# A change to a kernel

A Trainium2 kernel in raw Bass. Each change is traced through the code before it is run; then its result is given, and at the end why.

## The reference

~~~python
import numpy as np
import jax
import jax.numpy as jnp
def _softmax(x, axis=-1):
    return jax.nn.softmax(x, axis=axis)
def _gelu(x):
    return jax.nn.gelu(x, approximate=True)
def _silu(x):
    return jax.nn.silu(x)
def _sigmoid(x):
    return jax.nn.sigmoid(x)
def _layernorm(x, axis=-1, eps=1e-05):
    m = jnp.mean(x, axis=axis, keepdims=True)
    v = jnp.var(x, axis=axis, keepdims=True)
    return (x - m) / jnp.sqrt(v + eps)
def _scatter_add(tgt, idx, src, axis=0):
    return tgt.at[idx].add(src)
def _segment_sum(src, seg, n):
    return jax.ops.segment_sum(src, seg, n)
kernel_name = 'mk_prb_d1_jaxref_r4_77c99b'
def setup_inputs(seed: int=0):
    np.random.seed(seed)
    _w = jnp.asarray
    def _L0_attn_setup():
        import jax, jax.numpy as jnp
        import numpy as np
        B, N, D = (2, 512, 256)
        H, WS = (16, 128)
        DH = D // H
        HALF = WS // 2
        key = jax.random.key(seed)
        ks = jax.random.split(key, 5)
        return {'x': jax.random.normal(ks[0], (B, N, D), dtype=jnp.float32), 'Wqkv': jax.random.normal(ks[1], (D, 3 * D), dtype=jnp.float32) * 0.02, 'bqkv': jax.random.normal(ks[2], (3 * D,), dtype=jnp.float32) * 0.02, 'Wout': jax.random.normal(ks[3], (D, D), dtype=jnp.float32) * 0.02, 'bout': jax.random.normal(ks[4], (D,), dtype=jnp.float32) * 0.02}
    _L0_attn_in = _L0_attn_setup()
    def _L0_ffn_setup():
        import jax, jax.numpy as jnp
        import numpy as np
        NEG_INF = -1e+30
        def _moe_forward(x, router_w, router_b, w1, b1, w2, b2, top_k=2):
            B, S, D = x.shape
            E = router_w.shape[1]
            logits = jnp.einsum('bsd,de->bse', x, router_w) + router_b
            top_vals, top_idx = jax.lax.top_k(logits, top_k)
            keep = jax.nn.one_hot(top_idx, E, dtype=logits.dtype).sum(-2) > 0
            sparse_logits = jnp.where(keep, logits, NEG_INF)
            gating = jax.nn.softmax(sparse_logits, axis=-1)
            xf = x.reshape(-1, D)
            gf = gating.reshape(-1, E)
            h = jax.nn.relu(jnp.einsum('td,edh->eth', xf, w1) + b1[:, None, :])
            y = jnp.einsum('eth,ehd->etd', h, w2) + b2[:, None, :]
            out = jnp.einsum('etd,te->td', y, gf)
            return out.reshape(B, S, D)
        key = jax.random.key(seed)
        ks = jax.random.split(key, 5)
        B, S, D, E, H = (2, 512, 256, 8, 1024)
        scale = 0.02
        return {'x': jax.random.normal(ks[0], (B, S, D), dtype=jnp.float32), 'router_w': jax.random.normal(ks[1], (D, E), dtype=jnp.float32) * scale, 'router_b': jnp.zeros((E,), dtype=jnp.float32), 'w1': jax.random.normal(ks[2], (E, D, H), dtype=jnp.float32) * scale, 'b1': jnp.zeros((E, H), dtype=jnp.float32), 'w2': jax.random.normal(ks[3], (E, H, D), dtype=jnp.float32) * scale, 'b2': jnp.zeros((E, D), dtype=jnp.float32)}
    _L0_ffn_in = _L0_ffn_setup()
    _d = {'L0_attn_x': _L0_attn_in['x'], 'L0_attn_Wqkv': _L0_attn_in['Wqkv'], 'L0_attn_bqkv': _L0_attn_in['bqkv'], 'L0_attn_Wout': _L0_attn_in['Wout'], 'L0_attn_bout': _L0_attn_in['bout'], 'L0_ffn_router_w': _L0_ffn_in['router_w'], 'L0_ffn_router_b': _L0_ffn_in['router_b'], 'L0_ffn_w1': _L0_ffn_in['w1'], 'L0_ffn_b1': _L0_ffn_in['b1'], 'L0_ffn_w2': _L0_ffn_in['w2'], 'L0_ffn_b2': _L0_ffn_in['b2']}
    _x0 = _d['L0_attn_x']
    _d['L0_attn_x'] = jax.random.normal(jax.random.fold_in(jax.random.key(seed), 1), (8, 512, 256), dtype=_x0.dtype)
    del _x0
    return _d
def reference(L0_attn_x, L0_attn_Wqkv, L0_attn_bqkv, L0_attn_Wout, L0_attn_bout, L0_ffn_router_w, L0_ffn_router_b, L0_ffn_w1, L0_ffn_b1, L0_ffn_w2, L0_ffn_b2):
    def _L0_attn_ref(x, Wqkv, bqkv, Wout, bout):
        import jax, jax.numpy as jnp
        import numpy as np
        B, N, D = (2, 512, 256)
        H, WS = (16, 128)
        DH = D // H
        HALF = WS // 2
        b, n, d = x.shape
        scale = DH ** (-0.5)
        qkv = x @ Wqkv + bqkv
        q, k, v = jnp.split(qkv, 3, axis=-1)
        def heads(t):
            return t.reshape(b, n, H, DH).transpose(0, 2, 1, 3)
        q, k, v = (heads(q), heads(k), heads(v))
        scores = jnp.einsum('bhid,bhjd->bhij', q, k) * scale
        idx = jnp.arange(n)
        band = jnp.abs(idx[:, None] - idx[None, :]) <= HALF
        neg = jnp.asarray(jnp.finfo(scores.dtype).min, scores.dtype)
        scores = jnp.where(band[None, None], scores, neg)
        attn = jax.nn.softmax(scores, axis=-1)
        out = jnp.einsum('bhij,bhjd->bhid', attn, v)
        out = out.transpose(0, 2, 1, 3).reshape(b, n, d)
        return out @ Wout + bout
    def _L0_ffn_ref(x, router_w, router_b, w1, b1, w2, b2):
        import jax, jax.numpy as jnp
        import numpy as np
        NEG_INF = -1e+30
        def _moe_forward(x, router_w, router_b, w1, b1, w2, b2, top_k=2):
            B, S, D = x.shape
            E = router_w.shape[1]
            logits = jnp.einsum('bsd,de->bse', x, router_w) + router_b
            top_vals, top_idx = jax.lax.top_k(logits, top_k)
            keep = jax.nn.one_hot(top_idx, E, dtype=logits.dtype).sum(-2) > 0
            sparse_logits = jnp.where(keep, logits, NEG_INF)
            gating = jax.nn.softmax(sparse_logits, axis=-1)
            xf = x.reshape(-1, D)
            gf = gating.reshape(-1, E)
            h = jax.nn.relu(jnp.einsum('td,edh->eth', xf, w1) + b1[:, None, :])
            y = jnp.einsum('eth,ehd->etd', h, w2) + b2[:, None, :]
            out = jnp.einsum('etd,te->td', y, gf)
            return out.reshape(B, S, D)
        return _moe_forward(x, router_w, router_b, w1, b1, w2, b2, top_k=2)
    x = L0_attn_x
    xn = _layernorm(x, axis=-1)
    x = x + _L0_attn_ref(xn, L0_attn_Wqkv, L0_attn_bqkv, L0_attn_Wout, L0_attn_bout) + _L0_ffn_ref(xn, L0_ffn_router_w, L0_ffn_router_b, L0_ffn_w1, L0_ffn_b1, L0_ffn_w2, L0_ffn_b2)
    return x
_drawn_inputs = setup_inputs
def setup_inputs(seed=0):
    import zlib
    import numpy as np
    out = dict(_drawn_inputs(seed))
    spreads = {'L0_ffn_router_b': (0.0, 0.303), 'L0_ffn_b1': (0.0, 0.537), 'L0_ffn_b2': (0.0, 0.1)}
    factors = {'L0_attn_Wqkv': 6.085, 'L0_attn_bqkv': 7.665, 'L0_attn_Wout': 5.009, 'L0_attn_bout': 2.933}
    for name, (base, spread) in spreads.items():
        noise = np.random.default_rng([zlib.crc32(name.encode()), seed]).standard_normal(out[name].shape)
        drawn = base * np.exp(spread * noise) if base else spread * noise
        out[name] = jnp.asarray(drawn.astype(out[name].dtype))
    for name, factor in factors.items():
        out[name] = (out[name] * factor).astype(out[name].dtype)
    return out
~~~

## The kernel

This version passes the check below. Parts that the changes do not touch are left out, as marked.

~~~python
import math
from contextlib import ExitStack
import concourse.bass as bass
from concourse import mybir
from concourse.alu_op_type import AluOpType as ALU
F32 = mybir.dt.float32
F32R = mybir.dt.float32r
I32 = mybir.dt.int32
U32 = mybir.dt.uint32
ACT = mybir.ActivationFunctionType
AX = mybir.AxisListType.X
P = 128
B, N, D = 8, 512, 256
T = B * N
H, DH = 16, 16
HALF = 64
E, F = 8, 1024
DC = D // P
FC = F // P
TB = N // P
NT = T // P
HC = P // DH
# ... lines 23 to 26 left out
SLOTS = STEPS * ROWS
HT = SLOTS // P
EPS = 1e-5
GP = 2
# ... lines 31 to 33 left out
QW = N + HALF
SENT = -(-2 * NT // (B - 2))
LAST_SENT = 2 * NT - SENT * (B - 3)
QK_SPLIT = 4 * 2 * DC * N
SCALE = -DH ** -0.5
FAR = 3.0e38
ds = bass.ds
# ... lines 41 to 45 left out
        self.w1, self.b1_cols, self.w2, self.b2 = (inputs[n] for n in ("w1", "b1_cols", "w2", "b2"))
START = 1
def start(eng, sems):
    for sem in sems:
        eng.sem_inc(sem, START)
def load_stack(sp, g, b, n):
# ... lines 52 to 54 left out
    for h in range(2):
        for at, q, k in ((0, g.hi_rows, g.hi_rows), (1, g.hi_rows, g.lo_rows), (2, g.lo_rows, g.hi_rows)):
            rows = slice(h * HALF + at * DH, h * HALF + (at + 1) * DH)
# ... lines 58 to 63 left out
def norm_project(nc, g):
    with ExitStack() as ctx:
        def sb(name, shape, dt=F32):
            return ctx.enter_context(nc.sbuf_tensor(name, shape, dt))
        by = {"sp": [], "pool": [], "v": [], "act": [], "pe": []}
        def sem(name, engine):
            by[engine].append(ctx.enter_context(nc.semaphore(name)))
            return by[engine][-1]
        ps = ctx.enter_context(nc.psum_tensor("ps_project", [P, 8, 512], F32))
# ... lines 73 to 116 left out
        s_qkstore = g.s_qkstore
# ... lines 118 to 120 left out
        bank_t, bank_qk, bank_v = (0, 1), (2, 3), 4
        qk_hi = g.pool[:, 0:2 * 2 * DC * N].rearrange("p (r m n) -> p r m n", r=2, m=2 * DC)
        qk_lo = g.pool[:, 2 * 2 * DC * N:4 * 2 * DC * N].rearrange("p (r m n) -> p r m n", r=2, m=2 * DC)
        x_rows = g.x.rearrange("b (t p) d -> b p t d", p=P)
# ... lines 125 to 136 left out
        with nc.Block() as block:
            @block.sync
            def _(sp):
# ... lines 140 to 159 left out
                def batch(b, par):
                    for half in range(2):
                        m = slice(half * DC, (half + 1) * DC)
                        sp.wait_ge(s_qklo, 4 * b + DC * half + DC + QK0)
                        sp.sem_inc(g.tick, 1)
                        for split, of in ((g.hi_dram, qk_hi), (g.lo_dram, qk_lo)):
                            sp.dma_start(split[ds(b, 1), m].rearrange("b m p n -> (b p) m n"),
                                         of[:, par, m]).then_inc(s_qkstore[par], 16)
                        if half == 0 and more(b, 1):
                            sp.wait_ge(s_xn, b + 2 + START)
                            sp.sem_inc(g.tick, 1)
                            if more(b, 3):
                                sp.wait_ge(s_x, 16 * b + 48 + START)
                                sp.sem_inc(g.tick, 1)
                                load(b + 3, 1 - par)
                            sp.wait_ge(s_xnout, 16 * b + 16 + START)
                            sp.sem_inc(g.tick, 1)
                            store_xn(b + 1, 1 - par)
# ... lines 178 to 232 left out
            def _(v):
# ... lines 234 to 282 left out
                def batch(b, par):
                    for m in range(2 * DC):
                        if m == DC + 1 and more(b, 1):
                            lo_of_tokens(b + 1, 1 - par)
                        v.wait_ge(s_qkhi, 4 * b + m + 1 + START)
                        v.scalar_tensor_tensor(out=qk_lo[:, par, m].bitcast(F32R), in0=ps[:, bank_qk[m % 2], :],
                                               scalar=b_s[:, m:m + 1], in1=qk_hi[:, par, m],
                                               op0=ALU.add, op1=ALU.subtract).then_inc(s_qklo, 1)
                        if m == 0 and more(b, 1):
                            inverse_root(b + 1)
                        if m == 1 and more(b, 2):
                            statistics(b + 2, par)
                        if m >= DC:
                            n = m - DC
                            v.wait_ge(s_vhi, 2 * b + n + 1 + START)
                            v.tensor_tensor(g.v_of(b, 1, 2 * n).bitcast(F32R), v_tiles(n),
                                            g.v_of(b, 0, 2 * n), ALU.subtract).then_inc(s_vlo, 1)
                    lg_ps = ps[:, bank_v:bank_v + TB, D:D + 2 * E]
                    v.tensor_tensor(lg[:], lg_ps[:, :, E:2 * E],
                                    rb[:].unsqueeze(1).to_broadcast([P, TB, E]), ALU.add
                                    ).then_inc(s_lglo, 1)
                    v.wait_ge(s_lglo, b + 1 + START)
                    v.tensor_tensor(g.logits[:, ds(b * TB, TB), :], lg_ps[:, :, 0:E], lg[:], ALU.add
                                    ).then_inc(s_lgout, 1)
                each_batch(v, batch)
                v.wait_ge(s_lgout, B + START)
            @block.scalar
            def _(act):
# ... lines 311 to 314 left out
                def hi_of_tokens(b, ring):
                    for c in range(DC):
                        act.wait_ge(s_tr, 2 * b + c + 1 + START)
                        act.activation(xt_hi[:, ring, c], ps[:, bank_t[c], :], ACT.Copy).then_inc(s_hi, 1)
                def norm(b, ring, fresh=False):
                    act.wait_ge(s_rstd, b + 1 + START)
                    if not fresh:
                        act.wait_ge(s_tr, 2 * b - 2 + START)
                        act.sem_inc(g.tick, 1)
# ... lines 324 to 338 left out
                def batch(b, par):
                    for m in range(2 * DC):
                        if m == DC + 1 and more(b, 1):
                            hi_of_tokens(b + 1, 1 - par)
                        act.wait_ge(s_qk, 4 * b + m + 1 + START)
                        if m == 0:
                            act.wait_ge(s_qkstore[par], 32 * (b - par) + START)
                            act.sem_inc(g.tick, 1)
                        act.activation(qk_hi[:, par, m].bitcast(F32R), ps[:, bank_qk[m % 2], :], ACT.Identity,
                                       bias=b_s[:, m:m + 1]).then_inc(s_qkhi, 1)
                        if m == 0 and more(b, 1):
                            variance_root(b + 1)
                        if m == 1 and more(b, 1):
                            norm(b + 1, 1 - par)
                        if m >= DC:
                            n = m - DC
                            act.wait_ge(s_v, 2 * b + n + 1 + START)
                            act.activation(g.v_of(b, 0, 2 * n).bitcast(F32R), v_tiles(n), ACT.Copy).then_inc(s_vhi, 1)
                each_batch(act, batch)
            @block.tensor
            def _(pe):
# ... lines 360 to 370 left out
                def values(b, hi, lo, t):
                    n = 0
                    for c in range(DC):
                        for xx, w, end in ((hi, w_hi, WIDE), (hi, w_lo, 3 * D), (lo, w_hi, WIDE)):
                            ins = pe.matmul(ps[:, bank_v + t, 0:end - 2 * D], xx[:, c, t * P:(t + 1) * P],
                                            w[:, c, 2 * D:end], start=(n == 0), stop=(n == 5),
                                            skip_group_check=True)
# ... lines 378 to 380 left out
                def batch(b, par):
                    hi, lo = xt_hi[:, par], xt_lo[:, par]
                    pe.wait_ge(s_lo, 2 * b + 2 + START)
                    pe.sem_inc(g.tick, 1)
                    for m in range(2 * DC):
                        pe.wait_ge(s_qklo, 4 * b + m - 1 + QK0)
                        n = 0
                        for c in range(DC):
                            for w, xx in ((w_hi, hi), (w_hi, lo), (w_lo, hi)):
                                ins = pe.matmul(ps[:, bank_qk[m % 2], :], w[:, c, m * P:(m + 1) * P],
                                                xx[:, c, :], start=(n == 0), stop=(n == 5))
                                n += 1
                        ins.then_inc(s_qk, 1)
                        if m == 1:
                            pe.wait_ge(s_vlo, 2 * b + START)
                            pe.sem_inc(g.tick, 1)
                            pe.wait_ge(s_lgout, b + START)
                        if m in (1, 2):
                            values(b, hi, lo, m - 1)
                        if m == 2 and more(b, 1):
                            transpose_tokens(b + 1, 1 - par)
                    values(b, hi, lo, 2)
                    values(b, hi, lo, 3)
                each_batch(pe, batch)
def attend(nc, g):
    with ExitStack() as ctx:
        def sb(name, shape, dt=F32):
            return ctx.enter_context(nc.sbuf_tensor(name, shape, dt))
        by = {"sp": [], "pool": [], "v": [], "act": [], "pe": []}
        def sem(name, engine):
            by[engine].append(ctx.enter_context(nc.semaphore(name)))
            return by[engine][-1]
# ... lines 413 to 415 left out
        ps = ctx.enter_context(nc.psum_tensor("ps_attend", [P, 8, 512], F32))
        wo_hi = sb("wo_hi", [P, DC, D], F32R)
        wo_lo = sb("wo_lo", [P, DC, D], F32R)
        b_o = sb("b_o", [P, D])
# ... lines 420 to 434 left out
        part = sb("part", [P, 2, 2, NT])
# ... lines 436 to 443 left out
        xb = sb("xb", [P, TB, D])
        low = sb("low", [P, WT, TB])
        total = sb("total", [P, DC, TB, HC])
        inv_s = sb("inv_s", [P, TB, HC])
        inv = sb("inv", [P, TB, HC, DH])
        inv_t = sb("inv_t", [P, N])
        pt = sb("pt", [P, 2, 2, SPAN], F32R)
        a_hi = sb("a_hi", [P, DC, N], F32R)
        a_lo = sb("a_lo", [P, DC, N], F32R)
        entry = sb("entry_b", [P, SENT, 2])
        entry_at = sb("entry_at_b", [P, SENT], U32)
# ... lines 455 to 462 stand in the diff
        s_top = sem("s_top", "v")
        s_pick = sem("s_pick", "v")
        s_gap = sem("s_gap", "v")
        s_ratio = sem("s_ratio", "act")
# ... lines 467 to 469 left out
        s_vm = sem("s_vm", "pool")
# ... lines 471 to 478 left out
        s_invt = sem("s_invt", "pe")
        s_inv = sem("s_inv", "pool")
        s_invs = sem("s_invs", "act")
        s_a = sem("s_a", "v")
# ... lines 483 to 490 stand in the diff
        bank_s, bank_t, bank_o, bank_m = ((0, 1), (2, 3)), (4, 5), 6, 7
        heads = DC * HC
        x_rows = g.x.rearrange("b (t p) d -> b p t d", p=P)
        out_rows = g.out.rearrange("b (t p) d -> b p t d", p=P)
        def at_tile(i):
            return slice(W * i, W * i + (P if i == TB - 1 else W))
        def each_batch(eng, batch):
            batch(0, True, False)
            with eng.Fori(1, B - 1) as b:
                batch(b, False, False)
            batch(B - 1, False, True)
        with nc.Block() as block:
            @block.sync
            def _(sp):
                start(sp, by["sp"])
                sp.dma_start(wo_raw, g.Wout.rearrange("(c p) n -> p c n", p=P)).then_inc(s_in, 16)
                sp.dma_start(b_o[:], g.bout.partition_broadcast(P)).then_inc(s_in, 16)
                sp.dma_start(b_v[:], g.bqkv[2 * D:3 * D].rearrange("(c p) -> p c", p=P),
                             allow_slow_non_contiguous=True).then_inc(s_in, 16)
                def next_stack(b, n):
# ... lines 511 to 558 stand in the diff
                start(pool, by["pool"])
                def copy_entries(b, sent):
                    tiles = ds((b - 2) * SENT, sent)
                    pool.tensor_copy(entry[:, 0:sent], g.entry[:].rearrange("p t k w -> p (t k) w")[:, tiles, :]
# ... lines 563 to 566 left out
                    pool.sem_inc(g.tick, 1)
                def send(at):
                    pool.indirect_dma_start(
                        g.table_dram, bass.IndirectOffsetOnAxis(ap=entry_at[:, at:at + 1], axis=0),
                        entry[:, at, :], None, bounds_check=SLOTS - 1, oob_is_err=False).then_inc(s_sent, 16)
                def repeat_inverse(u):
# ... lines 573 to 583 stand in the diff
                    pool.sem_inc(g.tick, 1)
                    pool.tensor_tensor(a_lo[:, c], inv_t[:], a_hi[:, c].bitcast(F32), ALU.subtract).then_inc(s_alo, 1)
                def batch(b, first, last):
                    second = isinstance(b, int) and b == 1
                    for n in range(heads):
                        m, j, ring = heads * b + n, n % HC, n % 2
                        if not (first and n < 2):
                            pool.wait_ge(s_pv, m - 1 + START)
                            pool.sem_inc(g.tick, 1)
                        old = DH * ((j - 2) % HC)
                        pool.memset(v_m[:, ring, :, :, old:old + DH].rearrange("p h t d -> p (h t) d").bitcast(F32), 0.0)
                        pool.tensor_copy(v_m[:, ring, :, :, DH * j:DH * (j + 1)].rearrange("p h t d -> p (h t) d"),
                                         g.v_chunk(b, n // HC)[:, :, DH * j:DH * (j + 1)]
# ... lines 597 to 604 stand in the diff
                            sent = LAST_SENT if last else SENT
                            if n == 2:
                                copy_entries(b, sent)
                            if 2 <= n < 2 + sent:
                                send(n - 2)
# ... lines 610 to 630 stand in the diff
                def mask(b, k, half, fresh=False):
                    m, ring = heads * b + k, k % WT
                    if half == 0:
                        v.wait_ge(s_s, m + 1 + START)
                        if not fresh:
                            v.wait_ge(s_t, 2 * (m - WT + 1) + START)
                            v.sem_inc(g.tick, 1)
                    for i in (2 * half, 2 * half + 1):
                        cols = at_tile(i)
                        bank = bank_s[k % 2][i // 2]
                        ins = v.tensor_tensor_reduce(
                            out=wt[:, ring, cols], in0=ps[:, bank, cols.start % 512:(cols.stop - 1) % 512 + 1],
                            in1=edge[:] if i == TB - 1 else band[:], scale=1.0, scalar=FAR, op0=ALU.add, op1=ALU.min,
# ... lines 644 to 646 left out
                def lo_of_weights(b, k, h):
                    m, (hi, lo) = heads * b + k, (pt[:, k % 2, 0], pt[:, k % 2, 1])
                    f, l = h * 512, min(SPAN, h * 512 + 512)
                    v.wait_ge(s_phi, 2 * m + h + 1 + START)
                    v.tensor_tensor(lo[:, f:l], ps[:, bank_t[h], 0:l - f], hi[:, f:l].bitcast(F32),
                                    ALU.subtract).then_inc(s_plo, 1)
                def invert(b, c, fresh):
                    u = 2 * b + c
                    v.wait_ge(s_exp, heads * b + HC * (c + 1) + START)
                    if not fresh:
                        v.wait_ge(s_inv, u + START)
                    v.reciprocal(inv_s[:], total[:, c]).then_inc(s_rec, 1)
                def normalise(u):
                    v.wait_ge(s_pv, HC * (u + 1) + START)
# ... lines 661 to 667 stand in the diff
                def per_tile(a):
                    return a.unsqueeze(2).to_broadcast([P, NT, E])
                order = g.expert_rank.unsqueeze(1).to_broadcast([P, NT, E])
                def find_top(n, part):
                    left = g.logits if n == 0 else rest
                    if part == 0:
# ... lines 674 to 676 left out
                    elif part == 1:
# ... lines 678 to 681 left out
                    else:
# ... lines 683 to 685 left out
                        if n == 0:
                            v.scalar_tensor_tensor(out=rest, in0=pick[:, 0], scalar=-FAR, in1=left,
                                                   op0=ALU.mult, op1=ALU.add).then_inc(s_top, 1)
                            v.wait_ge(s_top, 6 + START)
                        else:
                            v.tensor_tensor(ratio[:], top[:, 1, :], top[:, 0, :], ALU.subtract).then_inc(s_gap, 1)
                            v.tensor_tensor(both, pick[:, 0], pick[:, 1], ALU.add).then_inc(s_pick, 1)
# ... lines 693 to 719 left out
                def place_tokens():
                    v.wait_ge(s_rank, 8 + START)
                    v.tensor_tensor(earlier, in_tile, through.rearrange("p e t -> p t e"), ALU.add).then_inc(s_rank, 1)
# ... lines 723 to 729 left out
                    v.tensor_reduce(slot[:].rearrange("p k t -> p (k t)"), placed.rearrange("p k t e -> p (k t) e"),
                                    AX, ALU.add).then_inc(s_rank, 1)
                def write_entries():
# ... lines 733 to 738 left out
                    v.tensor_copy(part[:], part_i[:]).then_inc(s_rank, 1)
# ... lines 740 to 743 left out
                    v.tensor_scalar(denom[:], ratio[:], 1.0, None, ALU.add).then_inc(s_rank, 1)
# ... lines 745 to 751 left out
                def name_steps():
# ... lines 753 to 756 left out
                    v.tensor_reduce(expert_f[:], passed, AX, ALU.add).then_inc(s_rank, 1)
                    v.wait_ge(s_rank, 19 + START)
                    v.tensor_scalar(g.step_expert[:], expert_f[:], float(E - 1), None, ALU.min)
                for k in range(WT - 1):
                    for half in range(2):
                        mask(0, k, half, True)
                def batch(b, first, last):
                    second = isinstance(b, int) and b == 1
                    for n in range(heads):
                        if n % HC == HC - 1:
# ... lines 767 to 774 stand in the diff
                        if first and n == 14:
                            count_tokens()
                        if second and n == 3:
                            place_experts()
                        if second and n == 5:
                            place_tokens()
                        if second and n == 11:
                            write_entries()
                        if second and n == 13:
                            name_steps()
                        for half in range(2):
                            lo_of_weights(b, n, half)
                            if not (last and n + 3 >= heads):
                                mask(b, n + 3, half, first and n == 0)
                        if first and n == 3:
                            v.wait_ge(s_wohi, 1 + START)
                            v.tensor_tensor(wo_lo[:], wo_raw, wo_hi[:].bitcast(F32), ALU.subtract
                                            ).then_inc(s_wolo, 1)
                            v.wait_ge(s_bias, 1 + START)
                            v.tensor_tensor(b_o[:], b_o[:], ps[:, bank_m, 0:D], ALU.add).then_inc(s_bo, 1)
                batch(0, True, False)
                batch(1, False, False)
                with v.Fori(2, B - 1) as b:
# ... lines 798 to 805 stand in the diff
                def exponentials(b, k, half):
                    m, c, j, ring = heads * b + k, k // HC % DC, k % HC, k % WT
                    if j == 0 and half == 0 and k:
                        act.wait_ge(s_rec, 2 * b + k // HC - 1 + START)
                    act.wait_ge(s_low, 2 * m + half + 1 + START)
                    for i in (2 * half, 2 * half + 1):
# ... lines 812 to 814 left out
                    if half:
                        ins.then_inc(s_exp, 1)
                def hi_of_weights(b, k, fresh):
# ... lines 818 to 820 left out
                    for h in range(2):
                        act.wait_ge(s_t, 2 * m + h + 1 + START)
                        f, l = h * 512, min(SPAN, h * 512 + 512)
                        act.activation(pt[:, k % 2, 0, f:l], ps[:, bank_t[h], 0:l - f], ACT.Copy).then_inc(s_phi, 1)
                def inverse_out(u, fresh):
                    act.wait_ge(s_invt, u + 1 + START)
                    if not fresh:
                        act.wait_ge(s_alo, u + START)
                    act.activation(inv_t[:, HALF:N], ps[:, bank_m, 0:N - HALF], ACT.Copy)
                    act.activation(inv_t[:, 0:HALF], ps[:, bank_m, N - HALF:N], ACT.Copy).then_inc(s_invs, 1)
# ... lines 831 to 833 left out
                def batch(b, first, last):
                    for n in range(heads):
                        hi_of_weights(b, n, first and n < 2)
                        if not (last and n + 1 >= heads):
                            exponentials(b, n + 1, 1)
                        if n % HC == 0 and not (first and n == 0):
                            inverse_out(2 * b + n // HC - 1, first and n == HC)
                        if first and n == 13:
                            act.wait_ge(s_gap, 1 + START)
                            act.activation(ratio[:], ratio[:], ACT.Exp).then_inc(s_ratio, 1)
                        if first and n == 2:
                            act.wait_ge(s_in, 48 + START)
                            act.activation(wo_hi[:], wo_raw, ACT.Copy).then_inc(s_wohi, 1)
                        if not (last and n + 2 >= heads):
                            exponentials(b, n + 2, 0)
# ... lines 849 to 851 left out
            def _(pe):
                start(pe, by["pe"])
                def scores(b, k, fresh=False):
# ... lines 855 to 860 left out
                    at = (2 * GP * (group % 2) + 2 * a + h) * QW
# ... lines 862 to 880 left out
                def weighted_values(b, k):
                    m, j, ring = heads * b + k, k % HC, k % 2
                    pe.wait_ge(s_vm, m + 1 + START)
                    pe.wait_ge(s_plo, 2 * m + 2 + START)
                    if j == 0:
                        pe.wait_ge(s_a, 2 * b + k // HC + START)
                    hi, lo = pt[:, ring, 0], pt[:, ring, 1]
                    for t, (a, z, o) in enumerate(((3 * HALF, 3 * P, 0), (3 * P, 5 * P, HALF),
                                                   (5 * P, 7 * P, 3 * HALF), (0, 3 * HALF, 5 * HALF))):
                        for p, (vv, w) in enumerate(((0, hi), (0, lo), (1, hi))):
                            rows = P if j == 0 and p == 0 else max(80, DH * (j + 1))
                            ins = pe.matmul(ps[0:rows, bank_o, o:o + z - a], v_m[:, ring, vv, t, 0:rows], w[:, a:z],
                                            start=(j == 0 and t == 0 and p == 0),
                                            stop=(j == HC - 1 and t == TB - 1 and p == 2),
                                            skip_group_check=True)
                    ins.then_inc(s_pv, 1)
                def transpose_inverse(u):
                    pe.wait_ge(s_inv, u + 1 + START)
                    for i in range(TB):
# ... lines 900 to 919 stand in the diff
                scores(0, 2)
                def batch(b, first, last):
# ... lines 922 to 938 stand in the diff
                                ins = pe.matmul(ps[:, bank_m, 0:D], b_v[:, c:c + 1].to_broadcast([P, P]),
                                                wo_raw[:, c, :], start=(c == 0), stop=(c == DC - 1))
                            ins.then_inc(s_bias, 1)
                        if first and n == 13:
                            sel = both.rearrange("p t e -> p (t e)")
                            pe.wait_ge(s_pick, 1 + START)
                            pe.wait_ge(s_invs, 1 + START)
                            pe.matmul(ps[:, bank_m, 0:NT * E], g.before, sel, start=True, stop=True).then_inc(s_count, 1)
                            pe.matmul(ps[:, bank_m, NT * E:2 * NT * E], g.ones, sel, start=True, stop=True,
                                      skip_group_check=True).then_inc(s_count, 1)
# ... lines 949 to 956 stand in the diff
            return ctx.enter_context(nc.sbuf_tensor(name, shape, dt))
        by = {"sp": [], "pool": [], "v": [], "act": [], "pe": []}
        def sem(name, engine):
            by[engine].append(ctx.enter_context(nc.semaphore(name)))
            return by[engine][-1]
        def dma_sem(name):
            return ctx.enter_context(nc.semaphore(name))
        ps = ctx.enter_context(nc.psum_tensor("ps_experts", [P, 8, 512], F32))
        w1_hi = sb("w1_hi", [P, DC, F], F32R)
        w1_lo = sb("w1_lo", [P, DC, F], F32R)
        w2_hi = sb("w2_hi", [P, FC, D], F32R)
        w2_lo = sb("w2_lo", [P, FC, D], F32R)
# ... lines 969 to 1004 left out
        bank_h, bank_t, bank_y = (0, 1, 2, 3), 4, (5, 6)
# ... lines 1006 to 1009 left out
        with nc.Block() as block:
            @block.sync
            def _(sp):
# ... lines 1013 to 1017 left out
                sp.dma_start(g.w1_of(E - 1), g.w1[E - 1].rearrange("(c p) f -> p c f", p=P)).then_inc(s_last, 16)
                sp.dma_start(g.w2_of(E - 1), g.w2[E - 1].rearrange("(m p) d -> p m d", p=P)).then_inc(s_last, 16)
# ... lines 1020 to 1022 left out
            def _(pool):
                start(pool, by["pool"])
                def gather(s, row_step, ring):
                    pool.tensor_copy(index[:, ring], g.rows[:, ds(2 * row_step, 2), 0].bitcast(U32)).then_inc(s_idx, 1)
                    pool.wait_ge(s_idx, s + 1 + START)
                    pool.sem_inc(g.tick, 1)
# ... lines 1029 to 1038 left out
                with pool.Fori(0, STEPS // RING) as trip:
                    for turn in range(RING):
                        s = RING * trip + turn
                        pool.tensor_copy(target[:], g.rows[:, ds(2 * s, 2), 0].bitcast(U32)).then_inc(s_target, 1)
                        pool.wait_ge(s_target, s + 1 + START)
                        pool.sem_inc(g.tick, 1)
                        pool.wait_ge(s_y, s + 1 + START)
                        pool.sem_inc(g.tick, 1)
# ... lines 1047 to 1051 left out
                        for h in range(2):
                            pool.wait_ge(s_g[h], 16 * s + 48)
                            pool.sem_inc(g.tick, 1)
                        pool.wait_ge(s_tr, s + 1 + START)
                        pool.sem_inc(g.tick, 1)
                        gather(s + 3, (s + 3) % STEPS, turn)
                        for h in range(2):
                            pool.wait_ge(s_sum[h], 16 * s + 16)
                            pool.sem_inc(s_summed if h else g.tick, 1)
# ... lines 1061 to 1063 left out
            def _(v):
# ... lines 1065 to 1088 left out
                first = expert_of(v, 0)
# ... lines 1090 to 1093 left out
                with v.Fori(0, STEPS // RING) as trip:
                    for turn in range(RING):
# ... lines 1096 to 1103 left out
                        v.sem_inc(g.tick, 1)
# ... lines 1105 to 1111 left out
                        v.sem_inc(g.tick, 1)
# ... lines 1113 to 1118 left out
            def _(act):
# ... lines 1120 to 1148 left out
                first = expert_of(act, 0)
# ... lines 1150 to 1215 left out
def build(nc, g):
    with ExitStack() as ctx:
        def sb(name, shape, dt=F32):
            return ctx.enter_context(nc.sbuf_tensor(name, shape, dt))
# ... lines 1220 to 1222 left out
        g.table_dram = nc.dram_tensor("table", (SLOTS, 2), F32).ap()
# ... lines 1224 to 1231 left out
        at = QK_SPLIT
        def carve(*shape, dt=F32):
            nonlocal at
            size = math.prod(shape)
# ... lines 1236 to 1243 left out
        g.late, g.ones, g.before = carve(P), carve(P), carve(P)
# ... lines 1245 to 1254 left out
        g.rows = sb("rows", [P, HT, 2])
# ... lines 1256 to 1262 left out
        def w1_of(e):
            return g.pool[:, ds(e * per_expert, DC * F)].rearrange("p (c f) -> p c f", c=DC)
        def w2_of(e):
            return g.pool[:, ds(e * per_expert + DC * F, FC * D)].rearrange("p (m d) -> p m d", m=FC)
        g.v_of, g.v_chunk, g.w1_of, g.w2_of = v_of, v_chunk, w1_of, w2_of
        g.tick = ctx.enter_context(nc.semaphore("tick"))
        g.s_qkstore = [ctx.enter_context(nc.semaphore(f"s_qkstore{par}")) for par in range(2)]
# ... lines 1270 to 1288 left out
def kernel(**inputs):
# ... lines 1290 to 1293 left out
    g = Shared({
        name: nc.dram_tensor(f"in_{name}", a.shape, mybir.dt.from_np(a.dtype), kind="ExternalInput").ap()
# ... lines 1296 to 1300 left out
~~~

## The check

Each version is built for the chip and then run in the instruction-level simulator with its race detector on. The run must end, and the outputs must be finite and agree with the reference within bounds. A version can fail by a data race, a semaphore race, a deadlock, NaN or inf, wrong values, a read of memory that it has not written, or a refusal by the build. The simulator fills memory that was never written with NaN and refuses most reads of bytes that still belong to an earlier tile.

## Change 1, to the kernel above

~~~diff
--- before.py
+++ after.py
@@ -455,8 +455,8 @@
         s_in = sem("s_in", "sp")
         s_wohi = sem("s_wohi", "act")
         s_wolo = sem("s_wolo", "v")
-        s_xb = sem("s_xb", "sp")
-        s_out = sem("s_out", "sp")
+        s_xb = [sem("s_xb0", "sp"), sem("s_xb1", "sp")]
+        s_out = [sem("s_out0", "sp"), sem("s_out1", "sp")]
         s_wload = sem("s_wload", "sp")
         s_bias = sem("s_bias", "pe")
         s_bo = sem("s_bo", "v")
@@ -483,8 +483,9 @@
         s_ahi = sem("s_ahi", "pool")
         s_alo = sem("s_alo", "pool")
         s_proj = sem("s_proj", "pe")
+        s_proj0 = sem("s_proj0", "pe")
         s_done = sem("s_done", "v")
-        s_biased = sem("s_biased", "pool")
+        s_biased = [sem("s_biased0", "pool"), sem("s_biased1", "pool")]
         s_entry = sem("s_entry", "pool")
         s_rows = sem("s_rows", "sp")
         s_sent = ctx.enter_context(nc.semaphore("s_sent"))
@@ -511,48 +512,79 @@
                     sp.wait_ge(s_s, heads * b + 2 * GP * (n - 1) + START)
                     sp.sem_inc(g.tick, 1)
                     load_stack(sp, g, b, n)
-                def batch(b, first, last=False):
+                def tokens(b, h):
+                    return slice(2 * h, 2 * h + 2), ds(b, 1)
+                def load_tokens(b, h):
+                    t, at = tokens(b, h)
+                    sp.dma_start(xb[:, t], x_rows[at, :, t].rearrange("b p t d -> (b p) t d")).then_inc(s_xb[h], 16)
+                def store_out(b, h):
+                    t, at = tokens(b, h)
+                    sp.wait_ge(s_done, 2 * b + h + 1 + START)
+                    sp.sem_inc(g.tick, 1)
+                    sp.dma_start(out_rows[at, :, t].rearrange("b p t d -> (b p) t d"), xb[:, t]).then_inc(s_out[h], 16)
+                def stored(b, h):
+                    sp.wait_ge(s_out[h], 16 * b + 16 + START)
+                    sp.sem_inc(g.tick, 1)
+                def load_w1(e):
+                    sp.wait_ge(s_wload, 32 * e + START)
+                    sp.sem_inc(g.tick, 1)
+                    sp.dma_start(g.w1_of(e), g.w1[ds(e, 1)].rearrange("e (c p) f -> (e p) c f", p=P)
+                                 ).then_inc(s_wload, 16)
+                def load_w2(e):
+                    sp.dma_start(g.w2_of(e), g.w2[ds(e, 1)].rearrange("e (m p) d -> (e p) m d", p=P)
+                                 ).then_inc(s_wload, 16)
+                def batch(b, second):
                     next_stack(b, 2)
+                    if not second:
+                        stored(b - 2, 1)
+                    load_tokens(b - 1, 1)
+                    load_w1(b - 1)
                     next_stack(b, 3)
-                    if not first:
-                        sp.wait_ge(s_done, 2 * b + START)
-                        sp.sem_inc(g.tick, 1)
-                        sp.dma_start(out_rows[ds(b - 1, 1)].rearrange("b p t d -> (b p) t d"), xb[:]
-                                     ).then_inc(s_out, 16)
-                    if not last:
-                        next_stack(b, 4)
-                    if not first:
-                        sp.wait_ge(s_out, 16 * b + START)
-                        sp.sem_inc(g.tick, 1)
-                    sp.dma_start(xb[:], x_rows[ds(b, 1)].rearrange("b p t d -> (b p) t d")).then_inc(s_xb, 16)
-                    if not first:
-                        sp.wait_ge(s_wload, 32 * b - 32 + START)
-                        sp.sem_inc(g.tick, 1)
-                        sp.dma_start(g.w1_of(b - 1), g.w1[ds(b - 1, 1)].rearrange("e (c p) f -> (e p) c f", p=P)
+                    store_out(b - 1, 0)
+                    next_stack(b, 4)
+                    stored(b - 1, 0)
+                    load_tokens(b, 0)
+                    load_w2(b - 1)
+                    next_stack(b, 5)
+                    store_out(b - 1, 1)
+                def first_batch():
+                    next_stack(0, 2)
+                    next_stack(0, 3)
+                    load_tokens(0, 0)
+                    for par in range(2):
+                        sp.wait_ge(g.s_qkstore[par], 32 * B + START)
+                    next_stack(0, 4)
+                    next_stack(0, 5)
+                def last_batch(b):
+                    next_stack(b, 2)
+                    stored(b - 2, 1)
+                    load_tokens(b - 1, 1)
+                    load_w1(b - 1)
+                    next_stack(b, 3)
+                    for h in range(2):
+                        store_out(b - 1, h)
+                    for h in range(2):
+                        stored(b - 1, h)
+                        load_tokens(b, h)
+                    sp.wait_ge(s_sent, 16 * 2 * NT)
+                    sp.dma_start(g.rows[:], g.table_dram.rearrange("(p h) w -> p h w", p=P)
+                                 ).then_inc(s_rows, 16)
+                    for half in range(2):
+                        m = slice(half * FC // 2, (half + 1) * FC // 2)
+                        sp.wait_ge(s_vm, heads * b + HC * (half + 1) + START)
+                        sp.dma_start(g.w2_of(b - 1)[:, m],
+                                     g.w2[ds(b - 1, 1)].rearrange("e (m p) d -> (e p) m d", p=P)[:, m]
                                      ).then_inc(s_wload, 16)
-                    if last:
-                        sp.wait_ge(s_sent, 16 * 2 * NT)
-                        sp.dma_start(g.rows[:], g.table_dram.rearrange("(p h) w -> p h w", p=P)
-                                     ).then_inc(s_rows, 16)
-                        for half in range(2):
-                            m = slice(half * FC // 2, (half + 1) * FC // 2)
-                            sp.wait_ge(s_vm, heads * b + HC * (half + 1) + START)
-                            sp.dma_start(g.w2_of(b - 1)[:, m],
-                                         g.w2[ds(b - 1, 1)].rearrange("e (m p) d -> (e p) m d", p=P)[:, m]
-                                         ).then_inc(s_wload, 16)
-                        sp.wait_ge(s_done, 2 * b + 2 + START)
-                        sp.dma_start(out_rows[ds(b, 1)].rearrange("b p t d -> (b p) t d"), xb[:]).then_inc(s_out, 16)
-                    else:
-                        if not first:
-                            sp.dma_start(g.w2_of(b - 1), g.w2[ds(b - 1, 1)].rearrange("e (m p) d -> (e p) m d", p=P)
-                                         ).then_inc(s_wload, 16)
-                        next_stack(b, 5)
-                batch(0, True)
-                with sp.Fori(1, B - 1) as b:
+                    for h in range(2):
+                        store_out(b, h)
+                first_batch()
+                batch(1, True)
+                with sp.Fori(2, B - 1) as b:
                     batch(b, False)
-                batch(B - 1, False, True)
+                last_batch(B - 1)
                 sp.wait_ge(s_rows, 16 + START)
-                sp.wait_ge(s_out, 16 * B + START)
+                for h in range(2):
+                    sp.wait_ge(s_out[h], 16 * B + START)
                 sp.wait_ge(s_wload, 32 * (E - 1) + 16 + START)
             @block.gpsimd
             def _(pool):
@@ -573,11 +605,23 @@
                     pool.wait_ge(s_rec, u + 1 + START)
                     pool.sem_inc(g.tick, 1)
                     pool.tensor_copy(inv[:], inv_s[:].unsqueeze(3).to_broadcast([P, TB, HC, DH])).then_inc(s_inv, 1)
-                def split_output(u, c, fresh):
+                def add_bias(b, h, n):
+                    if n == 0:
+                        pool.wait_ge(s_xb[h], 16 * b + 16 + START)
+                        pool.sem_inc(g.tick, 1)
+                    t = 2 * h + n
+                    ins = pool.tensor_tensor(xb[:, t], xb[:, t], b_o[:], ALU.add)
+                    if n == 1:
+                        ins.then_inc(s_biased[h], 1)
+                def split_output(b, c, fresh):
+                    u = 2 * b + c
                     pool.wait_ge(s_a, u + 1 + START)
                     pool.sem_inc(g.tick, 1)
                     if not fresh:
-                        pool.wait_ge(s_proj, u - c + START)
+                        if c == 0:
+                            pool.wait_ge(s_proj0, b + START)
+                        else:
+                            pool.wait_ge(s_proj, 2 * b + START)
                         pool.sem_inc(g.tick, 1)
                     pool.tensor_copy(a_hi[:, c], inv_t[:]).then_inc(s_ahi, 1)
                     pool.wait_ge(s_ahi, u + 1 + START)
@@ -597,8 +641,10 @@
                                          ).then_inc(s_vm, 1)
                         if j == HC - 1:
                             repeat_inverse(2 * b + n // HC)
-                        if j == 1 and not (first and n == 1):
-                            split_output(2 * b + n // HC - 1, (n // HC - 1) % DC, first)
+                        if n == 1 and not first:
+                            split_output(b - 1, 1, second)
+                        if n == HC + 5:
+                            split_output(b, 0, first)
                         if second and n == heads - 1:
                             pool.wait_ge(s_placed, 1 + START)
                         if not first and not second:
@@ -610,21 +656,20 @@
                             if n == heads - 2 and not last:
                                 pool.wait_ge(s_sent, 16 * SENT * (b - 1))
                                 pool.sem_inc(g.tick, 1)
-                        if n == heads - 3:
-                            if first:
+                        if n in (4, 5) and not first:
+                            add_bias(b - 1, 1, n - 4)
+                        if n in (14, 15):
+                            if first and n == 14:
                                 pool.wait_ge(s_bo, 1 + START)
-                            pool.wait_ge(s_xb, 16 * b + 16 + START)
-                            pool.sem_inc(g.tick, 1)
-                        for t in {heads - 3: (0,), heads - 2: (1, 2), heads - 1: (3,)}.get(n, ()):
-                            ins = pool.tensor_tensor(xb[:, t], xb[:, t], b_o[:], ALU.add)
-                        if n == heads - 1:
-                            ins.then_inc(s_biased, 1)
+                            add_bias(b, 0, n - 14)
+                            if last:
+                                add_bias(b, 1, n - 14)
                 batch(0, True, False)
                 batch(1, False, False)
                 with pool.Fori(2, B - 1) as b:
                     batch(b, False, False)
                 batch(B - 1, False, True)
-                split_output(2 * B - 1, DC - 1, False)
+                split_output(B - 1, 1, False)
             @block.vector
             def _(v):
                 start(v, by["v"])
@@ -661,7 +706,7 @@
                     v.wait_ge(s_invs, u + 1 + START)
                     v.tensor_tensor(inv_t[:], ps[:, bank_o, :], inv_t[:], ALU.mult).then_inc(s_a, 1)
                 def add_projected(b, h, bank=bank_m):
-                    v.wait_ge(s_biased, b + 1 + START)
+                    v.wait_ge(s_biased[h], b + 1 + START)
                     v.wait_ge(s_proj, 2 * b + h + 1 + START)
                     v.tensor_tensor(xb[:, 2 * h:2 * h + 2], ps[:, bank, :].rearrange("p (t d) -> p t d", d=D),
                                     xb[:, 2 * h:2 * h + 2], ALU.add).then_inc(s_done, 1)
@@ -767,8 +812,8 @@
                             invert(b, n // HC, first and n == HC - 1)
                         if n % HC == 1 and not (first and n == 1):
                             normalise(2 * b + n // HC - 1)
-                        if n in (5, 8) and not first:
-                            add_projected(b - 1, (n - 5) // 3)
+                        if n in ((5, 8) if last else (7, 15)) and not first:
+                            add_projected(b - 1, (n - 7) // 8 if not last else (n - 5) // 3)
                         if first and n in (3, 4, 5, 6, 11, 12):
                             k = (3, 4, 5, 6, 11, 12).index(n)
                             find_top(k // 3, k % 3)
@@ -798,8 +843,8 @@
                     batch(b, False, False)
                 batch(B - 1, False, True)
                 normalise(2 * B - 1)
-                add_projected(B - 1, 0)
-                add_projected(B - 1, 1, bank_t[0])
+                add_projected(B - 1, 0, bank_t[0])
+                add_projected(B - 1, 1, bank_t[1])
             @block.scalar
             def _(act):
                 start(act, by["act"])
@@ -900,20 +945,28 @@
                         ins = pe.transpose(ps[:, bank_m, i * P:(i + 1) * P],
                                            inv[:, i].rearrange("p h d -> p (h d)"), g.ident[:])
                     ins.then_inc(s_invt, 1)
-                def project(b, h, part=None, bank=bank_m):
-                    pe.wait_ge(s_wolo, 1 + START)
-                    pe.wait_ge(s_alo, 2 * b + 2 + START)
-                    if bank == bank_m:
-                        pe.wait_ge(s_done, 2 * b + h + START)
-                    products = [(t, c, a, w) for t in range(2) for c in range(DC)
+                def project(b, h, piece=0, pieces=1, bank=bank_m):
+                    products = [(c, t, a, w) for c in range(DC) for t in range(2)
                                 for a, w in ((a_hi, wo_hi), (a_lo, wo_hi), (a_hi, wo_lo))]
-                    third = len(products) // 3
-                    for k, (t, c, a, w) in enumerate(products):
-                        if part is None or k // third == part:
-                            tok = (2 * h + t) * P
-                            ins = pe.matmul(ps[:, bank, t * D:(t + 1) * D], a[:, c, tok:tok + P], w[:, c, :],
-                                            start=(k % 6 == 0), stop=(k % 6 == 5), skip_group_check=True)
-                    if part in (None, 2):
+                    size = len(products) // pieces
+                    here = range(piece * size, (piece + 1) * size)
+                    for k in here:
+                        c, t, a, w = products[k]
+                        if k % 6 == 0 or k == here[0]:
+                            pe.wait_ge(s_alo, 2 * b + c + 1 + START)
+                            pe.sem_inc(g.tick, 1)
+                        if k == 0:
+                            pe.wait_ge(s_wolo, 1 + START)
+                            if bank == bank_m:
+                                pe.wait_ge(s_done, 2 * b + h + START)
+                                pe.sem_inc(g.tick, 1)
+                        tok = (2 * h + t) * P
+                        ins = pe.matmul(ps[:, bank, t * D:(t + 1) * D], a[:, c, tok:tok + P], w[:, c, :],
+                                        start=(k % 6 % 3 == 0 and c == 0), stop=(k % 3 == 2 and c == DC - 1),
+                                        skip_group_check=True)
+                        if h and k == len(products) // 2 - 1:
+                            ins.then_inc(s_proj0, 1)
+                    if piece == pieces - 1:
                         ins.then_inc(s_proj, 1)
                 scores(0, 0, True)
                 scores(0, 1, True)
@@ -922,17 +975,24 @@
                     for n in range(heads):
                         after_first = not (first and n == 0)
                         transposes(b, n, not after_first)
-                        if n == HC and not first:
-                            pe.wait_ge(s_done, 2 * b + START)
-                            pe.sem_inc(g.tick, 1)
                         if n % HC == 0 and after_first:
+                            if not first:
+                                pe.wait_ge(s_done, (2 * b - 2 if n == 0 else 2 * b if last else 2 * b - 1) + START)
+                                pe.sem_inc(g.tick, 1)
                             transpose_inverse(2 * b + n // HC - 1)
                         if not (last and n + 3 >= heads):
                             scores(b, n + 3)
                         if after_first:
                             weighted_values(b, n - 1)
-                        if 2 <= n <= 7 and not first:
-                            project(b - 1, (n - 2) // 3, (n - 2) % 3)
+                        if last and 2 <= n <= 7:
+                            if n == 2:
+                                pe.wait_ge(s_invs, 2 * b + START)
+                            project(b - 1, (n - 2) // 3, (n - 2) % 3, 3)
+                        if not first and not last and n % HC in (1, 2, 3, 4, 5, 6):
+                            if n % HC == 1:
+                                pe.wait_ge(s_invs, 2 * b + n // HC + START)
+                                pe.sem_inc(g.tick, 1)
+                            project(b - 1, n // HC, n % HC - 1, 6)
                         if first and n == 1:
                             pe.wait_ge(s_in, 48 + START)
                             for c in range(DC):
@@ -949,8 +1009,9 @@
                 each_batch(pe, batch)
                 transpose_inverse(2 * B - 1)
                 weighted_values(B - 1, heads - 1)
-                project(B - 1, 0)
-                project(B - 1, 1, bank=bank_t[0])
+                for c in range(DC):
+                    for h in range(2):
+                        project(B - 1, h, c, DC, bank_t[h])
 def experts(nc, g):
     with ExitStack() as ctx:
         def sb(name, shape, dt=F32):
~~~

### Trace

1. Hunks in order.
 - Semaphores: `s_xb`, `s_out` and `s_biased` become pairs; `s_proj0` is new.
 - SP: `xb` is loaded and stored in halves, `load_w1` moves earlier, and `first_batch` and `last_batch` are new.
 - Pool: `add_bias` works per half; `split_output(b, c)` runs at n == 1 for c = 1 and at n == HC + 5 = 13 for c = 0.
 - Vector: `add_projected` moves to n = 7 and 15 (5 and 8 in the last batch); the final pair reads `bank_t[0]` and `bank_t[1]`.
 - PE: `project` orders its products (c, t) in place of (t, c), in 2, 3 or 6 pieces, with new `start`/`stop` expressions and new waits around `transpose_inverse`.

2. SP against PE, batch b = 1. `next_stack(1, 2)` waits for `s_s` at 16 + 4, which scores k = 3 gives at PE n = 0. `load_tokens(0, 1)` then feeds `add_bias(0, 1, ·)` at Pool n = 4. `next_stack(1, 3)` needs k = 7, PE n = 4. `store_out(0, 0)` needs `s_done` 1, from Vector n = 7. `next_stack(1, 4)` serves scores of batch 2 that PE reaches at n = 13, and it comes after an event at n = 7 and one at n = 8. `next_stack(1, 5)` follows k = 15, PE n = 12. `store_out(0, 1)` needs Vector n = 15, and the following batch's stack 2 is needed only at PE n = 5. No cycle appears.

3. Does half 1 of `xb` get overwritten too soon? In batch b, `stored(b - 2, 1)` waits `s_out[1]` >= 16(b-2)+16+START before `load_tokens(b - 1, 1)`. Batch 1 skips it, and half 1 has no earlier use. Half 0 has `stored(b - 1, 0)` before `load_tokens(b, 0)`. In batch 7, both halves of 6 are stored before either half of 7 is loaded. Each wait covers all increments issued so far on its semaphore, so partial DMA counts cannot mix.

4. `load_w1(b - 1)` formerly followed `s_done` 2b. Could it now overwrite values still being copied? The carving of `v_of` is left out. What is printed: `s_s` at 16b+4 comes after PE's `transpose_inverse(2b-1)`, which waits `s_inv` 2b, incremented by `repeat_inverse` on Pool after the n = 15 copy of batch b-1. So the copies from batch b-1 are ordered before that load. The batch-1 load into the q/k area follows the `g.s_qkstore[par]` waits in `first_batch`. The rest of the layout is not visible.

5. Pool's `split_output(b, 0)` at n = 13 overwrites `a_hi[:, 0]`. Its wait is `s_proj0` >= b. PE increments it once per batch, at h = 1, k == 5, the last c = 0 product of the second half; for batch 1 that is n = 11, piece 2. In-order matmul completion means h = 0 is past too. `split_output(b - 1, 1)` at n = 1 waits `s_proj` >= 2(b-1), so both halves of b-2 are done. In batch 7, `s_proj0` >= 7 comes at PE n = 6. The final `split_output(B - 1, 1, False)` waits `s_proj` 14. All satisfied.

6. `inv_t`: `inverse_out(2b)` at ACT n = 8 waits `s_alo` 2b, from Pool n = 1. `inverse_out(2b+1)`, at n = 0 of the next batch, waits 2b+1, from Pool n = 13. `normalise(2b)` at Vector n = 9 precedes that split. No circular wait.

7. Bank 7 (`bank_m`), middle batch. At n = 0, PE waits `s_done` 2b-2, so both halves of b-2 are read. Project half 0 at n = 1 waits `s_invs` 2b, so ACT has read the transposes. At n = 8, PE waits `s_done` 2b-1, Vector n = 7. At n = 9 it waits `s_invs` 2b+1 and again `s_done` 2b-1. Half 1 is read at Vector n = 15. Last batch: Vector reads at 5 and 8; PE n = 5 and n = 8 wait 2b-1 and 2b. No two engines meet in the bank unordered. Vector n = 7 needs `s_proj` from PE n = 6, which needs weights only through n = 5; no deadlock.

8. The tail uses banks 4 and 5. `weighted_values(7, 15)` waits `s_plo` for both halves of head 15, so Vector's and ACT's reads of `bank_t` are over before `project` writes there.

9. Now the accumulation flags. The order is c, then t, then three products: k = 0..2 are (c0, t0), 3..5 (c0, t1), 6..8 (c1, t0), 9..11 (c1, t1). The output is `ps[:, bank, t * D:(t + 1) * D]`, so t0 is columns 0..255 and t1 columns 256..511 of one 2 KiB bank, all 128 partitions. `start=(k % 6 % 3 == 0 and c == 0)` is true at k = 0 and at k = 3.

10. What does k = 3 do to t0? The Trainium skill's page "PSUM — Partial Sum Buffer" states that a first matmul clears the written bits of the whole bank on the quadrants it touches, not only its own columns, leaving the data. So after k = 3 the bits of columns 0..255 are clear while the c0 partial sum sits there unfinished.

11. k = 6 is (c1, t0) with `start` false. Its bits are clear, so it overwrites; k = 7 and 8 add to that. The c0 sum of t0 is lost. For t1, bits set at k = 3 remain, since no later start occurs, and its result is complete.

12. Is anything between k = 3 and k = 6 able to restore the bits? In pieces of 6, k = 3 lies in piece 1 and k = 6 in piece 3; the matmuls of scores and weighted values in between address other banks. Pieces of 3 and the tail's pieces of 2 keep the same sequence per bank. The former order finished t0 (k = 0..5) before t1 started, so the clear did no harm. `skip_group_check=True` tells the group check not to object to open groups.

13. Size of the fault: in every batch, tokens of t = 0 in both halves, 256 of 512, lose heads 0..7's share of the output projection. With `Wout` scaled by about 5 this is well beyond rounding. Values stay finite: the surviving sum is ordinary data.

14. Remaining places. `add_bias` first reads `b_o` at n = 14 after `s_bo`. In batch 7 it handles half 1 of batch 6 at n = 4, 5 and of batch 7 at n = 14, 15; Vector's `s_biased[h]` counts b + 1 match one increment per batch. The added Pool operands are SBUF only.

15. Weighing: the hand-shakes traced close, with the left-out pool layout the main residual for a race. The written-bit loss at k = 3 to k = 6 happens on every schedule and raises no error, so the run should end with finite outputs that disagree with the reference.

Verdict before the run: it gives wrong values (chance of passing: 3 in 100).

### Result

The version gave wrong values.

~~~text
output 0 (8, 512, 256): relative error 4.365e-01 (under 2e-2 is asked for); farthest at (1, 13, 51): 3.6807992458343506 for 11.421627044677734
~~~

## Trying a fix

Steps 9 to 11 found this fault. The message's 4.365e-01 is that lost c = 0 share; its farthest element, batch 1, token 13, lies in the t = 0 tile of half 0. A repair needs one start per bank, at k = 0, keeping the (c, t) order.

~~~diff
--- before.py
+++ after.py
@@ -963,5 +963,5 @@
                         tok = (2 * h + t) * P
                         ins = pe.matmul(ps[:, bank, t * D:(t + 1) * D], a[:, c, tok:tok + P], w[:, c, :],
-                                        start=(k % 6 % 3 == 0 and c == 0), stop=(k % 3 == 2 and c == DC - 1),
+                                        start=(k == 0), stop=(k % 3 == 2 and c == DC - 1),
                                         skip_group_check=True)
                         if h and k == len(products) // 2 - 1:
~~~

The start at k = 0 clears the bits of all 512 columns on all 128 partitions, so k = 3 overwrites the t = 1 columns without a flag and k = 6 and k = 9 add to both sums. Nothing else writes that bank between the pieces, tail included. No wait or count changes. The remaining risk is a fault in the left-out layout or a group check that `stop` at k = 8 offends; `skip_group_check=True` and the single start in `weighted_values` speak against it. Chance of passing: 94 in 100.

The patched version passed the check.

The run confirms the single `start`, and with it the waits, halves and early weight loads of the change in the check; the patched version was not run on a chip. The patch cures the fault and gives up nothing: pieces, the (c, t) order and `s_proj0` stay. No printed line shows another place to mend. The forecast's "Nothing else writes that bank between the pieces" rests partly on lines of `scores` and `transposes` that are left out.

## Why change 1 failed

The deciding rule is the Trainium skill's, in "PSUM — Partial Sum Buffer": a `start` clears the written bits of the whole bank on the quadrants that it writes, and a later matmul without it overwrites where the bit is clear. In the kernel before the change the shared bank was safe, because t was outermost and t0 was finished before t1 started. By that page the `stop` flag, `last_mm`, has no observable effect. A chip would be harmed too, with finite wrong sums and no error (not run).

The trace in hindsight. The forecast was right, and by the real cause. Steps 9 to 11 decided it, and they hold. Step 12 took the banks of `scores` partly from lines left out, and its reading of `skip_group_check=True` was a guess. In step 3, "both halves of 6 are stored" holds only for the issue of the stores: `load_tokens(7, 0)` waits for the first half's store to complete and not for the second's, which is enough because it writes only half 0. Step 4 left the pool layout open. The failing run ended, finite and with no race reported. The patched version differs from it only in the `start` flag and passes, so the new waits and the early weight loads pass the check too.

To carry over. When a change interleaves two accumulation groups that share a PSUM bank and quadrant, list the matmuls in issue order and check that no later `start` falls while another group in that bank and quadrant is unfinished. Disjoint columns do not protect it.
